# A change to a kernel

A Trainium2 kernel in raw Bass. Each change is traced through the code before it is run; then its result is given, and at the end why.

## The inputs

From the reference program:

~~~python
kernel_name = 'mk_seq_preln_d1_jaxref_r8_38cda3'
_drawn_inputs = setup_inputs
def setup_inputs(seed: int=0):
    np.random.seed(seed)
    _w = jnp.asarray
    def _L0_attn_setup():
        import jax, jax.numpy as jnp
        import numpy as np
        HEADS, D_MODEL, D_V = (16, 128, 64)
        D_K = D_MODEL // HEADS
        key = jax.random.key(seed)
        k1, k2, k3, k4, k5 = jax.random.split(key, 5)
        B, T = (2, 256)
        s = 1.0 / np.sqrt(D_MODEL)
        return {'x': jax.random.normal(k1, (B, T, D_MODEL), dtype=jnp.float32), 'Wq': jax.random.normal(k2, (D_MODEL, HEADS * D_K), dtype=jnp.float32) * s, 'Wk': jax.random.normal(k3, (D_MODEL, HEADS * D_K), dtype=jnp.float32) * s, 'Wv': jax.random.normal(k4, (D_MODEL, HEADS * D_V), dtype=jnp.float32) * s, 'Wo': jax.random.normal(k5, (HEADS * D_V, D_MODEL), dtype=jnp.float32) * (1.0 / np.sqrt(HEADS * D_V))}
    _L0_attn_in = _L0_attn_setup()
    def _L0_ffn_setup():
        import jax, jax.numpy as jnp
        import numpy as np
        NUM_EXPERTS = 8
        EXPERT_CAPACITY = 2.0
        key = jax.random.key(seed)
        k1, k2, k3, k4 = jax.random.split(key, 4)
        B, T, C, H, E = (4, 512, 128, 512, NUM_EXPERTS)
        x = jax.random.normal(k1, (B, T, C), jnp.float32)
        gate_w = jax.random.normal(k2, (C, E), jnp.float32) * 0.02
        w1 = jax.random.normal(k3, (E, C, H), jnp.float32) * 0.02
        w2 = jax.random.normal(k4, (E, H, C), jnp.float32) * 0.02
        return {'x': x, 'gate_w': gate_w, 'w1': w1, 'w2': w2}
    _L0_ffn_in = _L0_ffn_setup()
    _d = {'L0_attn_x': _L0_attn_in['x'], 'L0_attn_Wq': _L0_attn_in['Wq'], 'L0_attn_Wk': _L0_attn_in['Wk'], 'L0_attn_Wv': _L0_attn_in['Wv'], 'L0_attn_Wo': _L0_attn_in['Wo'], 'L0_ffn_gate_w': _L0_ffn_in['gate_w'], 'L0_ffn_w1': _L0_ffn_in['w1'], 'L0_ffn_w2': _L0_ffn_in['w2']}
    _x0 = _d['L0_attn_x']
    _d['L0_attn_x'] = jax.random.normal(jax.random.fold_in(jax.random.key(seed), 1), (16, 256, 128), dtype=_x0.dtype)
    del _x0
    return _d
def setup_inputs(seed=0):
    import zlib
    import numpy as np
    out = dict(_drawn_inputs(seed))
    spreads = {}
    factors = {'L0_ffn_gate_w': 5.358, 'L0_ffn_w1': 4.79, 'L0_ffn_w2': 4.711}
    for name, (base, spread) in spreads.items():
        noise = np.random.default_rng([zlib.crc32(name.encode()), seed]).standard_normal(out[name].shape)
        drawn = base * np.exp(spread * noise) if base else spread * noise
        out[name] = jnp.asarray(drawn.astype(out[name].dtype))
    for name, factor in factors.items():
        out[name] = (out[name] * factor).astype(out[name].dtype)
    return out
~~~

## The kernel

This version passes the check below. Parts that the changes do not touch are left out, as marked.

~~~python
from types import SimpleNamespace
import numpy as np
import concourse.bass as bass
from concourse import mybir
from contextlib import ExitStack
F32 = mybir.dt.float32
F32R = mybir.dt.float32r
BF16 = mybir.dt.bfloat16
ALU = mybir.AluOpType
ACT = mybir.ActivationFunctionType
AX = mybir.AxisListType
P = 128
B, T, D = 16, 256, 128
TB = T // P
H, DK, DV = 16, 8, 64
HG = 4
G = H // HG
ROWS = P // HG
UNITS = B * G
E, FF = 8, 512
CAP = 2 * T // E
HALF = B // 2
ROUNDS = CAP // 8
HC = FF // P
EPS = 1e-5
MASKED = -1e30
RING = 2
def has(index, n):
    return not isinstance(index, int) or 0 <= index < n
def await_count(engine, sem, count):
    if not isinstance(count, int) or count > 0:
        engine.wait_ge(sem, count)
def bcast(ap, axis, n):
    ap = ap.unsqueeze(axis)
    shape = list(ap.shape)
    shape[axis] = n
    return ap.broadcast_to(shape)
def f32(ap):
    return ap.bitcast(F32)
def block_kernel(nc, x, w_q, w_k, w_v, w_o, gate_w, w1, w2, out):
    x_tiles = x.rearrange("b (t p) d -> p (b t) d", p=P)
    out_tiles = out.rearrange("b (t p) d -> p (b t) d", p=P)
    with ExitStack() as ctx:
        def sb(name, shape, dt=F32, scope=ctx):
            return scope.enter_context(nc.sbuf_tensor(name, shape, dt))
        def sem(name, scope=ctx):
            return scope.enter_context(nc.semaphore(name))
# ... lines 48 to 55 left out
        route = routing(nc, sb, sem, gate_logit, ident)
# ... lines 57 to 59 left out
def routing(nc, sb, sem, gate_logit, ident):
# ... lines 61 to 69 left out
    slotT = sb("slotT", [P, TB, B, E])
    slot_no = sb("slot_no", [P, CAP])
    numbered = sem("numbered")
# ... lines 73 to 78 left out
    slotT_ready = sem("slotT_ready")
    SOFT = 5
    SEARCH = 1 + 2 * ROUNDS
    SLOTS = 3
    def shift(dve, half):
        tiles = slice(half * HALF * TB, (half + 1) * HALF * TB)
        nc.vector.tensor_reduce(out=neg_top[:, :], in_=gate_logit[:, tiles, :], axis=AX.X, op=ALU.max,
                                negate=True).then_inc(soft, 1)
        dve.wait_ge(soft, SOFT * half + 1)
        nc.vector.tensor_tensor(weight[:, :, :], gate_logit[:, tiles, :], bcast(neg_top[:, :], 2, E),
                                ALU.add).then_inc(soft, 1)
    def weigh(act, half):
        act.wait_ge(soft, SOFT * half + 2)
        nc.scalar.activation(weight[:, :, :], weight[:, :, :], ACT.Exp).then_inc(weight_done, 1)
    def share(dve, half):
        batches = slice(half * HALF, (half + 1) * HALF)
        dve.wait_ge(weight_done, half + 1)
        nc.vector.tensor_reduce(out=total[:, :], in_=weight[:, :, :], axis=AX.X, op=ALU.add).then_inc(soft, 1)
        dve.wait_ge(soft, SOFT * half + 3)
        nc.vector.reciprocal(total[:, :], total[:, :]).then_inc(soft, 1)
        dve.wait_ge(soft, SOFT * half + 4)
        for tb in range(TB):
            last = nc.vector.tensor_tensor(
                probs[:, tb, batches, :], weight[:, :, :].rearrange("p (b t) e -> p t b e", t=TB)[:, tb, :, :],
                bcast(total[:, :].rearrange("p (b t) -> p t b", t=TB)[:, tb, :], 2, E), ALU.mult)
        last.then_inc(soft, 1)
    def turn_probs(pe, half, bank):
        pe.wait_ge(soft, SOFT * (half + 1))
        for tb in range(TB):
            last = nc.tensor.transpose(
                bank[0:rows, tb * P:(tb + 1) * P],
                probs[:, tb, half * HALF:(half + 1) * HALF, :].rearrange("p b e -> p (b e)"), ident[:, :])
        last.then_inc(probsT_done, 1)
    def start_search(dve, half, bank):
        dve.wait_ge(probsT_done, half + 1)
        nc.vector.tensor_copy(left[:, :], bank[0:rows, 0:T]).then_inc(rounds, 1)
    def search(dve, half, first, end):
        for k in range(first, end):
            dve.wait_ge(rounds, SEARCH * half + 2 * k + 1)
            nc.vector.max(out=top8[:, k, :], in_=left[:, :]).then_inc(rounds, 1)
            dve.wait_ge(rounds, SEARCH * half + 2 * k + 2)
            nc.vector.match_replace(out=left[:, :], in_to_replace=top8[:, k, :], in_values=left[:, :],
                                    imm_value=-1.0).then_inc(rounds, 1)
    def number_slots(dve, half):
        dve.wait_ge(rounds, SEARCH * (half + 1))
        nc.vector.tensor_scalar(taken[:, :], left[:, :], 0.0, None, ALU.is_lt).then_inc(slots_done, 1)
        dve.wait_ge(slots_done, SLOTS * half + 1)
        nc.vector.tensor_tensor_scan(left[:, :], taken[:, :], taken[:, :], 0.0, ALU.add, ALU.max).then_inc(slots_done, 1)
        dve.wait_ge(slots_done, SLOTS * half + 2)
        nc.vector.tensor_tensor(slot_of[:, :], left[:, :], taken[:, :], ALU.mult).then_inc(slots_done, 1)
    def turn_slots(pe, half, bank):
        pe.wait_ge(slots_done, SLOTS * (half + 1))
        for tb in range(TB):
            last = nc.tensor.transpose(bank[:, tb * rows:(tb + 1) * rows], slot_of[:, tb * P:(tb + 1) * P],
                                       ident[0:rows, 0:rows])
        last.then_inc(slotT_done, 1)
    def keep_slots(dve, half, bank):
        dve.wait_ge(slotT_done, half + 1)
        nc.vector.tensor_copy(slotT[:, :, half * HALF:(half + 1) * HALF, :].rearrange("p t b e -> p t (b e)"),
                              bank[:, 0:TB * rows].rearrange("p (t n) -> p t n", t=TB)).then_inc(slotT_ready, 1)
    return SimpleNamespace(probs=probs, slotT=slotT, slot_no=slot_no, numbered=numbered, rounds=rounds,
                           slotT_ready=slotT_ready, SEARCH=SEARCH, shift=shift, weigh=weigh, share=share,
                           turn_probs=turn_probs, start_search=start_search, search=search,
                           number_slots=number_slots, turn_slots=turn_slots, keep_slots=keep_slots)
def attention(nc, x_tiles, w_q, w_k, w_v, w_o, gate_w, w1, w2,
              x_all, xg_hi, xg_lo, gate_logit, ident, w1_raw, w2_sb, experts_loaded, route):
    with ExitStack() as ctx:
        def sb(name, shape, dt=F32):
            return ctx.enter_context(nc.sbuf_tensor(name, shape, dt))
        def ps(name, shape):
            return ctx.enter_context(nc.psum_tensor(name, shape, F32))
        def sem(name):
            return ctx.enter_context(nc.semaphore(name))
# ... lines 152 to 250 left out
        XPART = B // 4
        def batches(engine, batch):
            for b in range(-2, 4):
                batch(b, b % 2)
            with engine.Fori(2, (B - 2) // 2) as pair:
                for k in range(2):
                    batch(pair * 2 + k, k)
            for b in range(B - 2, B + 3):
                batch(b, b % 2)
        block = ctx.enter_context(nc.Block())
        @block.sync
        def _(sp):
            sp.dma_start(x_all[:, 0:XPART * TB, :], x_tiles[:, 0:XPART * TB, :]).then_inc(x_loaded[0], 16)
            sp.dma_start(wqk_raw[:, 0, :], w_q).then_inc(wqk_loaded, 16)
            sp.dma_start(wqk_raw[:, 1, :], w_k).then_inc(wqk_loaded, 16)
            sp.dma_start(wv_raw[:, :], w_v).then_inc(wv_loaded, 16)
            sp.dma_start(wo_sb[:, :, :], w_o.rearrange("(c p) n -> p c n", p=P)).then_inc(wo_loaded, 16)
            sp.dma_start(gate_sb[:, :], gate_w).then_inc(wo_loaded, 16)
            for i in range(1, 4):
                part = slice(i * XPART * TB, (i + 1) * XPART * TB)
                sp.dma_start(x_all[:, part, :], x_tiles[:, part, :]).then_inc(x_loaded[i], 16)
            sp.dma_start(w1_raw[:, :, :], w1.rearrange("e c h -> c e h")).then_inc(experts_loaded, 16)
            sp.dma_start(w2_sb[:, :, :, :], w2.rearrange("e (k p) c -> p e k c", p=P)).then_inc(experts_loaded, 16)
        @block.gpsimd
        def _(pool):
            nc.gpsimd.memset(ident[:, :], 0.0).then_inc(consts, 1)
            nc.gpsimd.memset(ident_bf[:, :], 0.0).then_inc(consts, 1)
            nc.gpsimd.memset(causal[:, :], 0.0).then_inc(consts, 1)
            nc.gpsimd.memset(neg_half[:, :], -0.5)
            nc.gpsimd.memset(eps_sb[:, :], EPS).then_inc(consts, 1)
            pool.wait_ge(consts, 4)
            for m in (ident, ident_bf):
                nc.gpsimd.affine_select(out=m[:, :], in_=m[:, :], compare_op=ALU.not_equal, fill=1.0, base=0,
                                        pattern=[[-1, P]], channel_multiplier=1).then_inc(consts2, 1)
            nc.gpsimd.affine_select(out=causal[:, :], in_=causal[:, :], compare_op=ALU.is_ge, fill=MASKED,
                                    base=0, pattern=[[-1, P]], channel_multiplier=1).then_inc(consts2, 1)
            nc.gpsimd.iota(route.slot_no[:, :], pattern=[[1, CAP]], base=1, channel_multiplier=0,
                           allow_small_or_imprecise_dtypes=True).then_inc(route.numbered, 1)
            pool.wait_ge(lows_ready, 2)
            def batch(b, par):
                for j in range(G):
                    u, r = b * G + j, j % RING
                    if has(u, UNITS):
                        pool.wait_ge(inv0, u + 1)
                        await_count(pool, t_done, (u - 1) * 3)
                        nc.gpsimd.tensor_tensor(
                            probn[r][:, 0:HG * P].rearrange("p (i k) -> p i k", i=HG),
                            prob[r][:, 0:HG * P].rearrange("p (i k) -> p i k", i=HG),
                            bcast(inv[:, r, 0, :], 2, P), ALU.mult).then_inc(normed, 1)
                    if has(u + 2, UNITS):
                        pool.wait_ge(qk_ready, u + 3)
                        await_count(pool, s1_done, u + 1)
                        nc.gpsimd.tensor_tensor(k_diag[r][:, :, :], bcast(f32(kT[r][:, :]), 1, HG),
                                                bcast(own_block[:, :], 2, T), ALU.mult).then_inc(k_ready, 1)
                    if j == 3 and has(b + 2, B):
                        pool.wait_ge(stats1, b + 3)
                        nc.gpsimd.tensor_tensor(var1[:, :], mv1[:, :, 1], eps_sb[:, :], ALU.add).then_inc(var1_done, 1)
                        pool.wait_ge(var1_done, b + 3)
                        nc.gpsimd.tensor_tensor(rstd1[:, :], var1[:, :], neg_half[:, :], ALU.pow).then_inc(rstd1_done, 1)
                    if j == 0 and has(b - 2, B):
                        pool.wait_ge(stats2, b - 1)
                        nc.gpsimd.tensor_tensor(var2[:, :], mv2[:, :, 1], eps_sb[:, :], ALU.add).then_inc(var2_done, 1)
                        pool.wait_ge(var2_done, b - 1)
                        nc.gpsimd.tensor_tensor(rstd2[:, :], var2[:, :], neg_half[:, :], ALU.pow).then_inc(rstd2_done, 1)
                    if has(u, UNITS):
                        pool.wait_ge(inv1, u + 1)
                        nc.gpsimd.tensor_tensor(
                            probn[r][:, HG * P:].rearrange("p (i k) -> p i k", i=HG),
                            prob[r][:, HG * P:].rearrange("p (i k) -> p i k", i=HG),
                            bcast(inv[:, r, 1, :], 2, T), ALU.mult).then_inc(normed, 1)
            batches(pool, batch)
        @block.scalar
        def _(act):
            act.wait_ge(wqk_loaded, 32)
            for w in range(2):
                nc.scalar.activation(wqk_hi[:, w, :, :, :],
                                     bcast(wqk_raw[:, w, :].rearrange("p (h d) -> p h d", h=H), 2, 4),
                                     ACT.Copy, scale=(DK ** -0.5 if w == 0 else 1.0)).then_inc(w_hi, 1)
            act.wait_ge(wv_loaded, 16)
            nc.scalar.activation(wv_hi[:, :], wv_raw[:, :], ACT.Copy).then_inc(w_hi, 1)
            def exps(r, block_, scores, keys, first, done):
                for i in range(HG):
                    last = nc.scalar.activation(
                        prob[r][:, first + i * keys:first + (i + 1) * keys], scores[:, i, :], ACT.Exp,
                        bias=neg_max[:, r, block_, i:i + 1], accum_out=sums[:, r, block_, i:i + 1])
                last.then_inc(done, 1)
            def batch(b, par):
                for j in range(G):
                    u = b * G + j
                    r1, r2, rm = (j + 1) % RING, j % RING, (j + 1) % RING
                    if has(u + 2, UNITS):
                        act.wait_ge(qk_done, u + 3)
                        await_count(act, qk_ready, u + 1)
                        nc.scalar.activation(qk_hi[r2][:, :, :],
                                             misc_ps[(3 * j) % 2][:, :].rearrange("p (a t) -> p a t", a=2),
                                             ACT.Copy).then_inc(qk_hi_done, 1)
                    if has(u + 1, UNITS):
                        act.wait_ge(max0, u + 2)
                        await_count(act, normed, u * 2)
                        exps(r1, 0, s0_ps, P, 0, exp0)
                    if has(u - 1, UNITS):
                        act.wait_ge(t_done, (u - 1) * 3 + 1)
                        await_count(act, ctx_done, u - 2)
                        nc.scalar.activation(probT[rm][:, 0:512], t_ps[rm][:, :], ACT.Copy).then_inc(t_act, 1)
                    if j == 1 and has(b + 1, B):
                        act.wait_ge(xT_done, b + 2)
                        nc.scalar.activation(xT_hi[1 - par][:, :], misc_ps[(3 * j + 1) % 2][:, 0:T],
                                             ACT.Copy).then_inc(xT_hi_done, 1)
                    if has(u + 1, UNITS):
                        act.wait_ge(max1, u + 2)
                        exps(r1, 1, s1_ps, T, HG * P, exp1)
                    if has(u + 2, UNITS):
                        w, q = u + 2, (j + 2) % G
                        vb = par if j < 2 else 1 - par
                        act.wait_ge(v_done, w + 1)
                        await_count(act, ctx_done, w - q - G)
                        nc.scalar.activation(v_sb[vb][:, q % 2, (q // 2) * 512:(q // 2 + 1) * 512],
                                             misc_ps[(3 * j) % 2][:, :], ACT.Copy).then_inc(v_ready, 1)
                    if has(u - 1, UNITS):
                        act.wait_ge(t_done, (u - 1) * 3 + 2)
                        nc.scalar.activation(probT[rm][:, 512:1024], t_ps[1 - rm][:, :], ACT.Copy).then_inc(t_act, 1)
                    if j == 2 and has(b - 2, B):
                        act.wait_ge(xn2_ready, b - 1)
                        nc.scalar.activation(xg_hi[:, bass.ds((b - 2) * TB, TB), :], xn2[:, :, :],
                                             ACT.Copy).then_inc(xg_hi_done, 1)
                    if isinstance(b, int) and (b, j) == (B - 2, 1):
                        route.weigh(act, 0)
            batches(act, batch)
        @block.vector
        def _(dve):
# ... lines 381 to 387 left out
            nc.vector.tensor_tensor(low_diag[:, :, :], low_row[:, :, :, :, :].rearrange("p a i r d -> p a (i r d)"),
                                    bcast(ident[:, :], 1, 2), ALU.mult).then_inc(low_diags, 1)
            dve.wait_ge(low_diags, 1)
            nc.vector.tensor_reduce(out=minus_low[:, :], in_=low_diag[:, :, :], axis=AX.X,
# ... lines 392 to 403 left out
            for w in range(2):
                nc.vector.tensor_copy(wqk_lo[:, w, :, 1:4, :], bcast(f32(wqk_lo[:, w, :, 0, :]), 2, 3)).then_inc(w_lo, 1)
            dve.wait_ge(w_hi, 3)
            nc.vector.tensor_tensor(wv_lo[:, :], wv_raw[:, :], f32(wv_hi[:, :]), ALU.subtract).then_inc(w_lo, 1)
            def norm_stats(src, bn, mv, bn_done, bn_count, stats_done):
                nc.vector.memset(holds_wait[:, :], 0.0)
                for tb in range(TB):
                    last = nc.vector.bn_stats(bn[:, tb, :], src(tb))
                last.then_inc(bn_done, 1)
                dve.wait_ge(bn_done, bn_count)
                nc.vector.memset(holds_wait[:, :], 0.0)
                for tb in range(TB):
                    last = nc.vector.bn_aggr(mv[:, tb, :], bn[:, tb, :])
                last.then_inc(stats_done, 1)
            def norm(dst, src, mv, rstd, done):
                for tb in range(TB):
                    last = nc.vector.tensor_scalar(dst[:, tb, :], src(tb), mv[:, tb, 0:1], rstd[:, tb:tb + 1],
                                                   ALU.subtract, ALU.mult)
                last.then_inc(done, 1)
            def batch(b, par):
                for j in range(G):
# ... lines 425 to 463 left out
                    if has(u - 2, UNITS):
                        cb = par if j >= 2 else 1 - par
                        g = (j - 2) % G
                        dve.wait_ge(ctx_done, u - 1)
                        await_count(dve, wo_done, b - 1 if j >= 2 else b - 2)
                        nc.vector.tensor_copy(ctxT[cb][:, 2 * g:2 * g + 2, :], ctx_ps[:, :, :]).then_inc(ctx_ready, 1)
                    if j == 0 and has(b + 1, B):
# ... lines 471 to 507 left out
            def route_first_half(b, j):
                if (b, j) == (B - 2, 0):
                    dve.wait_ge(gate_ready, HALF)
                    route.shift(dve, 0)
                if (b, j) == (B - 2, 2):
                    route.share(dve, 0)
                if (b, j) == (B - 1, 0):
                    route.start_search(dve, 0, misc_ps[0])
                if b == B - 1 and j > 0:
                    route.search(dve, 0, (j - 1) * ROUNDS // 3, j * ROUNDS // 3)
                if (b, j) == (B, 0):
                    route.number_slots(dve, 0)
                if (b, j) == (B, 1):
                    route.keep_slots(dve, 0, misc_ps[0])
            batches(dve, batch)
        @block.tensor
        def _(pe):
# ... lines 525 to 528 left out
            def split_product(out_, w_h, w_l, x_h, x_l):
                nc.tensor.matmul(out_, w_h, x_h, start=True, stop=False)
                nc.tensor.matmul(out_, w_h, x_l, start=False, stop=False)
                return nc.tensor.matmul(out_, w_l, x_h, start=False, stop=True)
            def wo_product(to, context, tb):
                chunks = H * DV // P
                for c in range(chunks):
                    last = nc.tensor.matmul(to[:, tb * D:(tb + 1) * D], context[:, c, tb * P:(tb + 1) * P],
                                            wo_sb[:, c, :], start=(c == 0), stop=(c == chunks - 1))
                return last
            def batch(b, par):
                for j in range(G):
                    u = b * G + j
                    r1, r2, rm = (j + 1) % RING, j % RING, (j + 1) % RING
                    if has(u + 1, UNITS):
                        pe.wait_ge(k_ready, u + 2)
                        await_count(pe, exp1, u + 1)
                        for i in (0, 2):
                            nc.tensor.matmul(s1_ps[:, i:i + 2, :], qT[r1][:, P:T], k_diag[r1][:, i:i + 2, :],
                                             start=True, stop=False)
                            last = nc.tensor.matmul(s1_ps[:, i:i + 2, P:T], ident_bf[:, :], bcast(causal[:, :], 1, 2),
                                                    start=False, stop=True)
                        last.then_inc(s1_done, 1)
                    if j == 3 and has(b - 1, B):
                        wo_product(misc_ps[(3 * j + 1) % 2], ctxT[1 - par], 1).then_inc(wo_done, 1)
                    if has(u - 1, UNITS):
# ... lines 555 to 558 left out
                        for f in range(2):
                            await_count(pe, *((t_act, w * 2) if f == 0 else (t_dve, w)))
                            t = t_ps[rm if f == 0 else 1 - rm][:, :].rearrange("p (i q) -> p i q", i=2)
                            for i in range(2):
                                nc.tensor.transpose(t[:, i, 0:P], q0[:, 2 * f + i, :], ident[:, :])
                                last = nc.tensor.transpose(t[:, i, P:T], q1[:, 2 * f + i, 0:P], ident[:, :])
                            last.then_inc(t_done, 1)
                    if has(u - 2, UNITS):
                        w, g = u - 2, (j - 2) % G
                        vb = par if j >= 2 else 1 - par
                        pe.wait_ge(t_act, w * 2 + 2)
                        pe.wait_ge(t_dve, w + 1)
# ... lines 571 to 573 left out
                        for pair in range(2):
                            for kb in range(TB):
                                for half in range(2):
                                    i = 2 * pair + half
                                    h = g * HG + i
                                    rhs = (pt[:, i * T:(i + 1) * T] if kb == 0 else
                                           pt[:, HG * T + i * P:HG * T + (i + 1) * P])
                                    last = nc.tensor.matmul(ctx_ps[half * DV:(half + 1) * DV, pair, kb * P:T],
# ... lines 582 to 584 left out
                    if has(u + 2, UNITS):
                        w, q = u + 2, (j + 2) % G
                        xb = par if j < 2 else 1 - par
                        pe.wait_ge(qk_ready, w + 1)
                        toks = slice((q % 2) * P, (q % 2 + 1) * P)
# ... lines 590 to 599 left out
                    if has(u + 2, UNITS):
                        pe.wait_ge(k_ready, u + 3)
                        await_count(pe, exp0, u + 2)
                        nc.tensor.matmul(s0_ps[:, :, :], qT[r2][:, 0:P], k_diag[r2][:, :, 0:P], start=True, stop=False)
                        nc.tensor.matmul(s0_ps[:, :, :], ident_bf[:, :], bcast(causal[:, :], 1, HG),
                                         start=False, stop=True).then_inc(s0_done, 1)
                    if has(u + 3, UNITS):
                        w, g = u + 3, (j + 3) % G
                        xb = par if j < 1 else 1 - par
                        heads = slice(g * HG, (g + 1) * HG)
                        qk_ps = misc_ps[(3 * j + 1) % 2]
                        pe.wait_ge(xT_ready, b + 1 if j < 1 else b + 2)
                        await_count(pe, *[(gate_ready, b - 2), (xT_ready, b + 2 if has(b + 1, B) else B), (x2T_ready, b - 1),
                                          (x1_ready, b)][j])
                        for a in range(2):
                            last = split_product(qk_ps[:, a * T:(a + 1) * T],
                                                 wqk_hi[:, a, heads, :, :].rearrange("p h r d -> p (h r d)"),
                                                 wqk_lo[:, a, heads, :, :].rearrange("p h r d -> p (h r d)"),
                                                 xT_hi[xb][:, :], xT_lo[xb][:, :])
                        last.then_inc(qk_done, 1)
                    extra = misc_ps[(3 * j + 2) % 2]
                    if has(u + 2, UNITS):
                        pe.wait_ge(v_ready, u + 3)
                    if j == 0 and has(b + 1, B):
                        pe.wait_ge(xn1_ready, b + 2)
                        for tb in range(TB):
                            last = nc.tensor.transpose(extra[:, tb * P:(tb + 1) * P], xn1[:, tb, :], ident[:, :])
                        last.then_inc(xT_done, 1)
                    if isinstance(b, int) and (b, j) == (B - 1, 0):
                        pe.wait_ge(x2T_ready, b - 2)
                        pe.wait_ge(x1_ready, b - 1)
                        route.turn_probs(pe, 0, misc_ps[0])
                    if isinstance(b, int) and (b, j) == (B, 1):
                        pe.wait_ge(x1_ready, b - 1)
                        route.turn_slots(pe, 0, misc_ps[0])
                    if j == 1 and has(b - 2, B):
                        pe.wait_ge(xn2_ready, b - 1)
                        await_count(pe, gate_ready, b - 2)
                        for tb in range(TB):
                            last = nc.tensor.transpose(extra[:, tb * P:(tb + 1) * P], xn2[:, tb, :], ident[:, :])
                        last.then_inc(x2T_done, 1)
                    if j == 2 and has(b - 1, B):
                        pe.wait_ge(ctx_ready, b * G)
                        await_count(pe, x2T_ready, b - 1)
                        if isinstance(b, int) and b >= B - 1:
                            pe.wait_ge(*((route.rounds, 1) if b == B - 1 else (route.slotT_ready, 1)))
                        wo_product(extra, ctxT[1 - par], 0)
                    if j == 3 and has(b - 2, B):
                        pe.wait_ge(x2T_ready, b - 1)
                        for tb in range(TB):
                            last = nc.tensor.matmul(extra[:, tb * E:(tb + 1) * E], xn2T[:, tb * P:(tb + 1) * P],
                                                    gate_sb[:, :], start=True, stop=True)
                        last.then_inc(gate_done, 1)
            batches(pe, batch)
def experts(nc, out_tiles, x_all, xg_hi, xg_lo, ident, w1_raw, w2_sb, experts_loaded, route):
    with ExitStack() as ctx:
        def sb(name, shape, dt=F32):
            return ctx.enter_context(nc.sbuf_tensor(name, shape, dt))
        def ps(name, shape):
            return ctx.enter_context(nc.psum_tensor(name, shape, F32))
        def sem(name):
            return ctx.enter_context(nc.semaphore(name))
        TILES = B * TB
        EP = E // 2
        QB = 4
        STEPS = range(-4, B + 6)
        w1_hi = sb("w1_hi", [P, E, FF], F32R)
        w1_lo = sb("w1_lo", [P, E, FF], F32R)
        probs, slotT, slot_no = route.probs, route.slotT, route.slot_no
        pick = [sb(f"pick{r}", [P, TB, E * CAP], F32R) for r in range(RING)]
        xin_hi = [sb(f"xin_hi{r}", [P, E, QB, CAP], F32R) for r in range(RING)]
        xin_lo = [sb(f"xin_lo{r}", [P, E, QB, CAP], F32R) for r in range(RING)]
        hT = [sb(f"hT{r}", [P, 2, HC, QB * CAP]) for r in range(RING)]
        y_sb = [sb(f"y_sb{r}", [P, QB, EP, D]) for r in range(RING)]
        put = [w1_raw[:, r * TB:(r + 1) * TB, :] for r in range(RING)]
        putT = [sb(f"putT{r}", [P, EP, T]) for r in range(RING)]
        pick_hi_ps = ps("pick_hi_ps", [P, E, CAP])
        pick_lo_ps = ps("pick_lo_ps", [P, E, CAP])
        h_ps = [ps(f"h_ps{r}", [P, 2, QB * CAP]) for r in range(RING)]
        y_ps = ps("y_ps", [P, QB, D])
        putT_ps = ps("putT_ps", [P, EP, T])
        out_ps = ps("out_ps", [P, TB, D])
        turned_ps = putT_ps[:, 0:2, :].rearrange("p e t -> p (e t)")
        def picked_ps(b):
            if b < QB and b % 2:
                turned = putT_ps[:, :, :].rearrange("p (a e) (s t) -> p a (e s) t", a=2, s=T // CAP)
                return turned[:, 0, :, :], turned[:, 1, :, :]
            return pick_hi_ps[:, :, :], pick_lo_ps[:, :, :]
        def picked_before(b):
            return b - 1 if b < QB else b
        w1_hi_done = sem("w1_hi_done")
        w1_ready = sem("w1_ready")
        pick_ready = sem("pick_ready")
        pick_done = sem("pick_done")
        xin_hi_ready = sem("xin_hi_ready")
        xin_lo_ready = sem("xin_lo_ready")
        h_done = sem("h_done")
        h_ready = sem("h_ready")
        y_done = sem("y_done")
        y_ready = sem("y_ready")
        put_ready = sem("put_ready")
        putT_done = sem("putT_done")
        putT_ready = sem("putT_ready")
        out_done = sem("out_done")
        out_ready = sem("out_ready")
        stored = sem("stored")
        block = ctx.enter_context(nc.Block())
        @block.sync
        def _(sp):
            with sp.Fori(0, B) as b:
                sp.wait_ge(out_ready, b + 1)
                sp.dma_start(out_tiles[:, bass.ds(b * TB, TB), :], x_all[:, bass.ds(b * TB, TB), :]).then_inc(stored, 16)
            sp.wait_ge(stored, 16 * B)
        @block.gpsimd
        def _(pool):
            pool.wait_ge(experts_loaded, 32)
            for ep in range(EP):
                pair = slice(2 * ep, 2 * ep + 2)
                pool.wait_ge(w1_hi_done, ep + 1)
                nc.gpsimd.tensor_tensor(w1_lo[:, pair, :], w1_raw[:, pair, :], f32(w1_hi[:, pair, :]),
                                        ALU.subtract).then_inc(w1_ready, 1)
        @block.scalar
        def _(act):
            act.wait_ge(experts_loaded, 32)
            for n in STEPS:
                b = n + 4
                if has(b, EP):
                    pair = slice(2 * b, 2 * b + 2)
                    nc.scalar.activation(w1_hi[:, pair, :], w1_raw[:, pair, :], ACT.Copy).then_inc(w1_hi_done, 1)
                if has(b, B):
                    act.wait_ge(pick_done, b + 1)
                    await_count(act, h_done, (b // QB - 1) * 16)
                    nc.scalar.activation(xin_hi[b // QB % RING][:, :, b % QB, :], picked_ps(b)[0],
                                         ACT.Copy).then_inc(xin_hi_ready, 1)
                if has(n, B):
                    await_count(act, y_done, n - 1)
                    for k in range(4):
                        act.wait_ge(h_done, 4 * n + k + 1)
                        nc.scalar.activation(hT[n % RING][:, k // 2, 2 * (k % 2):2 * (k % 2) + 2, :],
                                             h_ps[k % 2][:, :, :], ACT.Gelu).then_inc(h_ready, 1)
                if n == 0:
                    route.weigh(act, 1)
                b = n - 5
                if has(b, B):
                    act.wait_ge(putT_done, b + 1)
                    await_count(act, out_done, b - 1)
                    nc.scalar.activation(putT[b % RING][:, :, :], putT_ps[:, :, :], ACT.Copy).then_inc(putT_ready, 1)
        @block.vector
        def _(dve):
            dve.wait_ge(route.slotT_ready, 1)
            dve.wait_ge(route.numbered, 1)
            def picks(b):
                if has(b, B):
                    await_count(dve, pick_done, b - 1)
                    for tb in range(TB):
                        last = nc.vector.tensor_tensor(
                            pick[b % RING][:, tb, :].rearrange("p (e s) -> p e s", e=E),
                            bcast(slot_no[:, :], 1, E), bcast(slotT[:, tb, b, :], 2, CAP), ALU.is_equal)
                    last.then_inc(pick_ready, 1)
            def route_second_half(n):
                if n == -1:
                    route.shift(dve, 1)
                if n == 0:
                    route.share(dve, 1)
                if n == 1:
                    route.start_search(dve, 1, turned_ps)
                    route.search(dve, 1, 0, ROUNDS // 2)
                if n == 2:
                    route.search(dve, 1, ROUNDS // 2, ROUNDS)
                    route.number_slots(dve, 1)
                if n == 3:
                    route.keep_slots(dve, 1, turned_ps)
                    dve.wait_ge(route.slotT_ready, 2)
            picks(0)
            for n in STEPS:
                if n != 3:
                    picks(n + 5)
                b = n + 4
                if has(b, B):
                    dve.wait_ge(pick_done, b + 1)
                    await_count(dve, h_done, (b // QB - 1) * 16)
                    nc.vector.tensor_copy(xin_lo[b // QB % RING][:, :, b % QB, :], picked_ps(b)[1]).then_inc(xin_lo_ready, 1)
                m = n - 1
                if has(m, B):
                    dve.wait_ge(y_done, m + 1)
                    await_count(dve, out_done, (m // QB - 1) * QB)
                    nc.vector.tensor_copy(y_sb[m // QB % RING][:, :, m % EP, :], y_ps[:, :, :]).then_inc(y_ready, 1)
                b = n - 4
                if has(b, B):
                    if b == 0:
                        dve.wait_ge(w1_ready, EP)
                        dve.wait_ge(w1_hi_done, EP)
                    await_count(dve, putT_done, b - 1)
                    for tb in range(TB):
                        for e in range(E):
                            last = nc.vector.tensor_scalar(
                                put[b % RING][:, tb, e * CAP:(e + 1) * CAP], slot_no[:, :],
                                slotT[:, tb, b, e:e + 1], probs[:, tb, b, e:e + 1], ALU.is_equal, ALU.mult)
                    last.then_inc(put_ready, 1)
                route_second_half(n)
                if n == 3:
                    picks(n + 5)
                b = n - 6
                if has(b, B):
                    dve.wait_ge(out_done, b + 1)
                    nc.vector.tensor_tensor(x_all[:, b * TB:(b + 1) * TB, :], out_ps[:, :, :],
                                            x_all[:, b * TB:(b + 1) * TB, :], ALU.add).then_inc(out_ready, 1)
        @block.tensor
        def _(pe):
            for n in STEPS:
                b = n + 4
                if has(b, B):
                    pe.wait_ge(pick_ready, b + 1)
                    await_count(pe, xin_hi_ready, picked_before(b))
                    await_count(pe, xin_lo_ready, picked_before(b))
                    for part, to in zip((xg_hi, xg_lo), picked_ps(b)):
                        for tb in range(TB):
                            last = nc.tensor.matmul(to, part[:, b * TB + tb, :], pick[b % RING][:, tb, :],
                                                    start=(tb == 0), stop=(tb == TB - 1))
                    last.then_inc(pick_done, 1)
                if has(n, B):
                    if n < EP:
                        pe.wait_ge(w1_ready, n + 1)
                    quarter = n // QB
                    pe.wait_ge(xin_hi_ready, (quarter + 1) * QB)
                    pe.wait_ge(xin_lo_ready, (quarter + 1) * QB)
                    for k in range(4):
                        e = 2 * (n % EP) + k // 2
                        await_count(pe, h_ready, 4 * n + k - 1)
                        for c in range(2):
                            hidden = slice((2 * (k % 2) + c) * P, (2 * (k % 2) + c + 1) * P)
                            xh = xin_hi[quarter % RING][:, e, :, :].rearrange("p b s -> p (b s)")
                            xl = xin_lo[quarter % RING][:, e, :, :].rearrange("p b s -> p (b s)")
                            to = h_ps[k % 2][:, c, :]
                            nc.tensor.matmul(to, w1_hi[:, e, hidden], xh, start=True, stop=False)
                            nc.tensor.matmul(to, w1_hi[:, e, hidden], xl, start=False, stop=False)
                            last = nc.tensor.matmul(to, w1_lo[:, e, hidden], xh, start=False, stop=True)
                        last.then_inc(h_done, 1)
                m = n - 1
                if has(m, B):
                    pe.wait_ge(h_ready, 4 * (m + 1))
                    await_count(pe, y_ready, m)
                    for q in range(QB):
                        for c in range(HC):
                            for half in range(2):
                                last = nc.tensor.matmul(y_ps[half * CAP:(half + 1) * CAP, q, :],
                                                        hT[m % RING][:, half, c, q * CAP:(q + 1) * CAP],
                                                        w2_sb[:, 2 * (m % EP) + half, c, :],
                                                        start=(c == 0), stop=(c == HC - 1))
                    last.then_inc(y_done, 1)
                if n == 0:
                    route.turn_probs(pe, 1, turned_ps)
                if n == 2:
                    route.turn_slots(pe, 1, turned_ps)
                b = n - 5
                if has(b, B):
                    if b == 0:
                        pe.wait_ge(route.slotT_ready, 2)
                    pe.wait_ge(put_ready, b + 1)
                    await_count(pe, putT_ready, b)
                    for ep in range(EP):
                        for tb in range(TB):
                            last = nc.tensor.transpose(putT_ps[:, ep, tb * P:(tb + 1) * P],
                                                       put[b % RING][:, tb, ep * P:(ep + 1) * P], ident[:, :])
                    last.then_inc(putT_done, 1)
                b = n - 6
                if has(b, B):
                    pe.wait_ge(putT_ready, b + 1)
                    pe.wait_ge(y_ready, (b // QB + 1) * EP)
                    await_count(pe, out_ready, b)
                    for tb in range(TB):
                        for ep in range(EP):
                            last = nc.tensor.matmul(out_ps[:, tb, :], putT[b % RING][:, ep, tb * P:(tb + 1) * P],
                                                    y_sb[b // QB % RING][:, b % QB, ep, :],
                                                    start=(ep == 0), stop=(ep == EP - 1))
                    last.then_inc(out_done, 1)
INPUTS = ["L0_attn_x", "L0_attn_Wq", "L0_attn_Wk", "L0_attn_Wv", "L0_attn_Wo",
          "L0_ffn_gate_w", "L0_ffn_w1", "L0_ffn_w2"]
def kernel(**inputs):
    import concourse.bacc as bacc
    from concourse.bass_utils import run_bass_kernel_spmd
    nc = bacc.Bacc("TRN2", target_bir_lowering=False, num_devices=1)
    arrays, aps = {}, []
    for name in INPUTS:
        a = np.ascontiguousarray(inputs[name])
        arrays[f"in_{name}"] = a
        aps.append(nc.dram_tensor(f"in_{name}", a.shape, mybir.dt.from_np(a.dtype), kind="ExternalInput").ap())
    result = nc.dram_tensor("out_0", [B, T, D], F32, kind="ExternalOutput").ap()
    block_kernel(nc, *aps, result)
    r = run_bass_kernel_spmd(nc, [arrays], core_ids=[0])
    return r.results[0]["out_0"]
~~~

## The check

Each version is built for the chip and then run in the instruction-level simulator with its race detector on. The run must end, and the outputs must be finite and agree with the reference within bounds. A version can fail by a data race, a semaphore race, a deadlock, NaN or inf, wrong values, a read of memory that it has not written, or a refusal by the build. The simulator fills memory that was never written with NaN and refuses most reads of bytes that still belong to an earlier tile. The race detector takes semaphore waits and drains, with what follows from them, as order. Queue order serves between TensorE's matmuls and transposes, except in the row-tile case below; on another engine it does not order a compute instruction's write after an earlier compute instruction's read, whatever the distance. It also counts as data races, when nothing orders them, two engines on one PSUM bank and 32-partition quadrant, reads included; two matmuls from different row tiles of one tiling mode into one bank and quadrant; and two Pool instructions in which different Q7 cores both read or both write the same 16 partitions, the cores being counted from each operand's start partition. A wait on an engine's compute instruction covers its earlier compute instructions. Most reads of SBUF or PSUM bytes last written under another tensor's name are refused, padding included.

## Change 1, to the kernel above

~~~diff
--- before.py
+++ after.py
@@ -659,7 +659,6 @@
             return ctx.enter_context(nc.psum_tensor(name, shape, F32))
         def sem(name):
             return ctx.enter_context(nc.semaphore(name))
-        TILES = B * TB
         EP = E // 2
         QB = 4
         STEPS = range(-4, B + 6)
@@ -679,7 +678,6 @@
         y_ps = ps("y_ps", [P, QB, D])
         putT_ps = ps("putT_ps", [P, EP, T])
         out_ps = ps("out_ps", [P, TB, D])
-        turned_ps = putT_ps[:, 0:2, :].rearrange("p e t -> p (e t)")
         def picked_ps(b):
             if b < QB and b % 2:
                 turned = putT_ps[:, :, :].rearrange("p (a e) (s t) -> p a (e s) t", a=2, s=T // CAP)
@@ -690,6 +688,7 @@
         w1_hi_done = sem("w1_hi_done")
         w1_ready = sem("w1_ready")
         pick_ready = sem("pick_ready")
+        pick_rest_ready = sem("pick_rest_ready")
         pick_done = sem("pick_done")
         xin_hi_ready = sem("xin_hi_ready")
         xin_lo_ready = sem("xin_lo_ready")
@@ -712,8 +711,18 @@
             sp.wait_ge(stored, 16 * B)
         @block.gpsimd
         def _(pool):
+            pool.wait_ge(route.slotT_ready, 1)
+            pool.wait_ge(route.numbered, 1)
+            def pick_rest(b):
+                if has(b, QB):
+                    await_count(pool, pick_done, b - 1)
+                    nc.gpsimd.tensor_tensor(
+                        pick[b % RING][:, 1, :].rearrange("p (e s) -> p e s", e=E),
+                        bcast(slot_no[:, :], 1, E), bcast(slotT[:, 1, b, :], 2, CAP), ALU.is_equal).then_inc(pick_rest_ready, 1)
+            pick_rest(0)
             pool.wait_ge(experts_loaded, 32)
             for ep in range(EP):
+                pick_rest(ep + 1)
                 pair = slice(2 * ep, 2 * ep + 2)
                 pool.wait_ge(w1_hi_done, ep + 1)
                 nc.gpsimd.tensor_tensor(w1_lo[:, pair, :], w1_raw[:, pair, :], f32(w1_hi[:, pair, :]),
@@ -726,6 +735,8 @@
                 if has(b, EP):
                     pair = slice(2 * b, 2 * b + 2)
                     nc.scalar.activation(w1_hi[:, pair, :], w1_raw[:, pair, :], ACT.Copy).then_inc(w1_hi_done, 1)
+                if b == 0:
+                    route.weigh(act, 1)
                 if has(b, B):
                     act.wait_ge(pick_done, b + 1)
                     await_count(act, h_done, (b // QB - 1) * 16)
@@ -737,8 +748,6 @@
                         act.wait_ge(h_done, 4 * n + k + 1)
                         nc.scalar.activation(hT[n % RING][:, k // 2, 2 * (k % 2):2 * (k % 2) + 2, :],
                                              h_ps[k % 2][:, :, :], ACT.Gelu).then_inc(h_ready, 1)
-                if n == 0:
-                    route.weigh(act, 1)
                 b = n - 5
                 if has(b, B):
                     act.wait_ge(putT_done, b + 1)
@@ -751,34 +760,33 @@
             def picks(b):
                 if has(b, B):
                     await_count(dve, pick_done, b - 1)
-                    for tb in range(TB):
+                    for tb in range(TB if b >= QB else 1):
                         last = nc.vector.tensor_tensor(
                             pick[b % RING][:, tb, :].rearrange("p (e s) -> p e s", e=E),
                             bcast(slot_no[:, :], 1, E), bcast(slotT[:, tb, b, :], 2, CAP), ALU.is_equal)
                     last.then_inc(pick_ready, 1)
             def route_second_half(n):
-                if n == -1:
-                    route.shift(dve, 1)
+                if n == -3:
+                    route.share(dve, 1)
                 if n == 0:
-                    route.share(dve, 1)
+                    route.start_search(dve, 1, out_ps[:, :, :].rearrange("p t d -> p (t d)"))
+                    route.search(dve, 1, 0, ROUNDS // 2)
                 if n == 1:
-                    route.start_search(dve, 1, turned_ps)
-                    route.search(dve, 1, 0, ROUNDS // 2)
-                if n == 2:
                     route.search(dve, 1, ROUNDS // 2, ROUNDS)
                     route.number_slots(dve, 1)
-                if n == 3:
-                    route.keep_slots(dve, 1, turned_ps)
+                if n == 2:
+                    route.keep_slots(dve, 1, out_ps[:, :, :].rearrange("p t d -> p (t d)"))
                     dve.wait_ge(route.slotT_ready, 2)
             picks(0)
+            route.shift(dve, 1)
             for n in STEPS:
-                if n != 3:
-                    picks(n + 5)
+                picks(n + 5)
                 b = n + 4
                 if has(b, B):
                     dve.wait_ge(pick_done, b + 1)
                     await_count(dve, h_done, (b // QB - 1) * 16)
                     nc.vector.tensor_copy(xin_lo[b // QB % RING][:, :, b % QB, :], picked_ps(b)[1]).then_inc(xin_lo_ready, 1)
+                route_second_half(n)
                 m = n - 1
                 if has(m, B):
                     dve.wait_ge(y_done, m + 1)
@@ -796,9 +804,6 @@
                                 put[b % RING][:, tb, e * CAP:(e + 1) * CAP], slot_no[:, :],
                                 slotT[:, tb, b, e:e + 1], probs[:, tb, b, e:e + 1], ALU.is_equal, ALU.mult)
                     last.then_inc(put_ready, 1)
-                route_second_half(n)
-                if n == 3:
-                    picks(n + 5)
                 b = n - 6
                 if has(b, B):
                     dve.wait_ge(out_done, b + 1)
@@ -810,6 +815,8 @@
                 b = n + 4
                 if has(b, B):
                     pe.wait_ge(pick_ready, b + 1)
+                    if has(b, QB):
+                        pe.wait_ge(pick_rest_ready, b + 1)
                     await_count(pe, xin_hi_ready, picked_before(b))
                     await_count(pe, xin_lo_ready, picked_before(b))
                     for part, to in zip((xg_hi, xg_lo), picked_ps(b)):
@@ -817,6 +824,8 @@
                             last = nc.tensor.matmul(to, part[:, b * TB + tb, :], pick[b % RING][:, tb, :],
                                                     start=(tb == 0), stop=(tb == TB - 1))
                     last.then_inc(pick_done, 1)
+                if n == -1:
+                    route.turn_probs(pe, 1, out_ps[:, :, :].rearrange("p t d -> p (t d)"))
                 if has(n, B):
                     if n < EP:
                         pe.wait_ge(w1_ready, n + 1)
@@ -835,6 +844,8 @@
                             nc.tensor.matmul(to, w1_hi[:, e, hidden], xl, start=False, stop=False)
                             last = nc.tensor.matmul(to, w1_lo[:, e, hidden], xh, start=False, stop=True)
                         last.then_inc(h_done, 1)
+                if n == 2:
+                    route.turn_slots(pe, 1, out_ps[:, :, :].rearrange("p t d -> p (t d)"))
                 m = n - 1
                 if has(m, B):
                     pe.wait_ge(h_ready, 4 * (m + 1))
@@ -847,14 +858,8 @@
                                                         w2_sb[:, 2 * (m % EP) + half, c, :],
                                                         start=(c == 0), stop=(c == HC - 1))
                     last.then_inc(y_done, 1)
-                if n == 0:
-                    route.turn_probs(pe, 1, turned_ps)
-                if n == 2:
-                    route.turn_slots(pe, 1, turned_ps)
                 b = n - 5
                 if has(b, B):
-                    if b == 0:
-                        pe.wait_ge(route.slotT_ready, 2)
                     pe.wait_ge(put_ready, b + 1)
                     await_count(pe, putT_ready, b)
                     for ep in range(EP):
@@ -867,6 +872,8 @@
                     pe.wait_ge(putT_ready, b + 1)
                     pe.wait_ge(y_ready, (b // QB + 1) * EP)
                     await_count(pe, out_ready, b)
+                    if b == 0:
+                        pe.wait_ge(route.slotT_ready, 2)
                     for tb in range(TB):
                         for ep in range(EP):
                             last = nc.tensor.matmul(out_ps[:, tb, :], putT[b % RING][:, ep, tb * P:(tb + 1) * P],
~~~

### Trace

1. Hunks in order.
- `TILES` and the `turned_ps` view of `putT_ps` are removed; semaphore `pick_rest_ready` is added.
- Pool gains `slotT_ready`/`numbered` waits and `pick_rest(b)`, b=0..3, writing `pick[b % 2][:, 1, :]`.
- ACT's `route.weigh(act, 1)` moves from n=0 to n=-4.
- DVE `picks` writes only tb=0 for b<4. `shift` moves before the loop, `share` to n=-3, the search to n=0 and 1, and `keep_slots` to n=2. These sit before the `y_sb` copy and use `out_ps`. `picks(8)` moves to the top of n=3.
- PE waits on `pick_rest_ready`. `turn_probs` moves to n=-1 and `turn_slots` before y at n=2, both into `out_ps`. The `slotT_ready >= 2` wait moves from the first putT transposes to the first out matmuls.

2. Removed names. `TILES` has no use in the printed `experts`. `turned_ps` was used in the two DVE calls and two PE calls, all replaced; the `turned` in `picked_ps` is a local of its own. No dangling name.

3. New Pool instruction: is it legal? Output is F32R in SBUF, as is `w1_lo` from Pool. Inputs are `slot_no` and `slotT` in SBUF, broadcast by zero steps on free dims, with dim 0 at 128 partitions. No PSUM operand. `ALU.is_equal` on Pool is the one new feature; the Trainium skill does not list Pool's comparisons, but it describes elementwise work there as ordinary code on the cores. No printed rule refuses it. All operands start at partition 0, so the cores keep their own 16 partitions.

4. `pick` ordering, first trips. Pool b=0 and b=1 have counts -1 and 0, hence no wait. These are the first writes of the slots. b=2 waits `pick_done >= 1`: PE has finished reading slot 0 for batch 0, and PE had itself waited for `pick_rest_ready >= 1`. b=3 waits 2. DVE writes tb=0 while Pool writes tb=1, which are disjoint bytes. PE b waits `pick_ready >= b+1` and `pick_rest_ready >= b+1`, so both halves are there.
Hand-over: DVE `picks(4)` writes both halves of slot 0 after `pick_done >= 3`; PE's batch 2 followed `pick_rest_ready >= 3`, so Pool's write precedes. `picks(5)` follows through 4. The ordering is transitive.

5. Can Pool's interleaving deadlock? Pool runs pick_rest(0), `experts_loaded`, pick_rest(1), w1_lo 0 (`w1_hi_done` 1), pick_rest(2) (`pick_done` 1), w1_lo 1 (`w1_hi_done` 2), pick_rest(3) (`pick_done` 2), w1_lo 2 (3), w1_lo 3 (4). ACT gives `w1_hi_done` 1 first, then weigh (`soft >= 7`), then xin_hi(0) on `pick_done` 1, which needs only pick_rest(0). `w1_hi_done` 2 comes at n=-3 before ACT's wait on `pick_done` 2. `pick_done` 2 needs pick_rest(1), already issued. `pick_done` 4 needs pick_rest(3), which lies behind w1_lo 1 alone. `w1_hi_done` 4 follows xin_hi(2) on `pick_done` 3. No cycle.

6. Softmax counts. After half 0, `soft` is 5. `shift(dve, 1)` takes it to 6 and 7 (waiting 6 between), before any loop wait on DVE. ACT weigh waits 7 and gives `weight_done` 2. DVE at n=-3 waits `weight_done >= 2`, then takes `soft` to 8, 9, 10. PE at n=-1 waits 10. The chain is forward only.

7. Is `gate_logit` settled when `shift` runs this early? Its writer is in left-out lines. The printed waits before `shift` are `slotT_ready >= 1` and `numbered`, neither of which reaches the last gate copies near b=B+1. Formerly `pick_done` waits also lay between. What remains is the end of attention's `nc.Block()`. The original code already needs that boundary to be a full completion point: ACT writes `w1_hi` into space allocated after attention's stack closes, guarded only by `experts_loaded`, a DMA count. A boundary that makes ACT's write safe after other engines' attention accesses has drained those engines, DVE included. This is an inference from the printed code, and some doubt stays with it.

8. `out_ps` as scratch: size and bank. It is [128, 2, 128] fp32, 256 columns. `turn_probs` writes 64 partitions × 256, and `start_search` reads exactly that. `turn_slots` writes 128 × 128 and `keep_slots` reads exactly that. Banks: pick 2, h 2, y 1, putT 2, total 7; `out_ps` is a half bank in the eighth, with no neighbour. So no other tensor's PE writes meet DVE's reads there.
Ordering: start_search follows `probsT_done` 2. `turn_slots` follows `slots_done` 6, whose DVE increment covers the earlier copy. `keep_slots` follows `slotT_done` 2. The first out matmul at n=6 waits `slotT_ready >= 2`, placed before the tb loop. Closed on each side.

9. `putT_ps` after its wait was removed. At n=5 the transposes write banks last read as `picked_ps(3)`. PE at b=4 waited for both xin counts at `picked_before(4)`=4, so batch 3's readers are done. No routing data lives there any more, so nothing needs the dropped wait.

10. Search progress. DVE n=0: picks(5) (`pick_done` 4), xin_lo(4) (`pick_done` 5 from PE's n=0 start), then `probsT_done` 2 from PE's n=-1. `rounds`: SEARCH=17, so half 1 starts at 17, the copy gives 18, and k=0 waits 18. k=0..3 end at 26; at n=1, k=4 waits 17+9=26; the end is 34, and `number_slots` waits 34. `slots_done` goes 4, 5, 6.
PE n=2: batch 6 needs `pick_ready` 7 and xin counts 6, all from DVE and ACT at n=1 or earlier; then h; then turn_slots waits 6 from DVE n=1, ahead of the y copy there. That DVE part needs only `pick_done` 6 from PE's n=1 start. PE's y for m=1 waits `y_ready` 1, from DVE n=1 after the search, needing `y_done` 1 from PE n=1. Fine.
DVE n=2: keep_slots waits for PE's turn_slots, which follows h n=2; h needs ACT's `h_ready` up to 10, and ACT n=2 needs `y_done` 1 and `pick_done` 7, both earlier. Then y copy m=1 waits `y_done` 2, which PE issues after turn_slots without needing DVE n=2's y copy. No cycle.

11. Same-engine reads on DVE. `picks(8)` at n=3 reads second-half `slotT` after the explicit `slotT_ready >= 2` at n=2; its pick slot waits `pick_done` 7. picks(7) at n=2 reads first-half bytes only, and Pool reads b<4, disjoint from keep_slots' writes. `probs` second half is read by put from b=8; `probsT_done >= 2` follows PE's `soft >= 10`, so the writes are ordered.

12. PE neighbours. turn_slots contracts 64 rows starting at partition 0; nothing else is open in that bank, and it touches no h or y bank. Each out group later starts with `start=(ep == 0)`, so leftover bits do not matter.

13. Weighing: no fault was found. The riskiest new access is the reuse of `out_ps`, closed by `slots_done` 6 and by `pe.wait_ge(route.slotT_ready, 2)` before the first out matmul. Residual doubt lies with the early `shift` across the block boundary and `is_equal` on Pool. The forecast is that it passes.

Verdict before the run: it passes the check (chance of passing: 86 in 100).

### Result

The version was refused by the build.

~~~text
AssertionError: tensor_tensor on nc.gpsimd: is_equal with in0 dt.float32, in1 dt.float32 and out dt.float32r has no Pool-engine datapath: with a floating-point out the Pool engine runs only pow, or add, subtract and mult on floating-point inputs (neuron-cc: NCC_IBIR766 "the Pool engine only supports pow/add/subtract/mult for float TensorTensor", or NCC_IXCG966 / NCC_IXCG083 when in0 is a 32- or 64-bit integer); use nc.vector.tensor_tensor
  line 59, in block_kernel: experts(nc, out_tiles, x_all, xg_hi, xg_lo, ident, w1_raw, w2_sb, experts_loaded, route)
  line 712, in experts: @block.gpsimd
  line 722, in _: pick_rest(0)
  line 719, in pick_rest: nc.gpsimd.tensor_tensor(
~~~

## Trying a fix

The fault is the item left open in steps 3 and 13: `ALU.is_equal` on Pool. The message refuses it at line 719, reached from `pick_rest(0)` at line 722, for float32 inputs and a float32r output; with a floating-point output Pool runs only pow, add, subtract and mult. The comparison belongs on Vector, for both token blocks.

~~~diff
--- before.py
+++ after.py
@@ -689,5 +689,4 @@
         w1_ready = sem("w1_ready")
         pick_ready = sem("pick_ready")
-        pick_rest_ready = sem("pick_rest_ready")
         pick_done = sem("pick_done")
         xin_hi_ready = sem("xin_hi_ready")
@@ -712,16 +711,6 @@
         @block.gpsimd
         def _(pool):
-            pool.wait_ge(route.slotT_ready, 1)
-            pool.wait_ge(route.numbered, 1)
-            def pick_rest(b):
-                if has(b, QB):
-                    await_count(pool, pick_done, b - 1)
-                    nc.gpsimd.tensor_tensor(
-                        pick[b % RING][:, 1, :].rearrange("p (e s) -> p e s", e=E),
-                        bcast(slot_no[:, :], 1, E), bcast(slotT[:, 1, b, :], 2, CAP), ALU.is_equal).then_inc(pick_rest_ready, 1)
-            pick_rest(0)
             pool.wait_ge(experts_loaded, 32)
             for ep in range(EP):
-                pick_rest(ep + 1)
                 pair = slice(2 * ep, 2 * ep + 2)
                 pool.wait_ge(w1_hi_done, ep + 1)
@@ -761,5 +750,5 @@
                 if has(b, B):
                     await_count(dve, pick_done, b - 1)
-                    for tb in range(TB if b >= QB else 1):
+                    for tb in range(TB):
                         last = nc.vector.tensor_tensor(
                             pick[b % RING][:, tb, :].rearrange("p (e s) -> p e s", e=E),
@@ -816,6 +805,4 @@
                 if has(b, B):
                     pe.wait_ge(pick_ready, b + 1)
-                    if has(b, QB):
-                        pe.wait_ge(pick_rest_ready, b + 1)
                     await_count(pe, xin_hi_ready, picked_before(b))
                     await_count(pe, xin_lo_ready, picked_before(b))
~~~

Vector again writes both blocks of every `pick` before `pick_ready`, with the instruction form it already used, so the refused instruction and its semaphore are gone. The early softmax, the search in `out_ps` and the moved waits remain. Their counts, `soft` 10, `rounds` 34 and `slots_done` 6, run forward. The remaining risk is a fault that the refusal hid, above all `shift` reading `gate_logit` soon after the attention block ends. A pass is likely. Chance of passing: 88 in 100.

The patched version passed the check.

The run confirms that with `picks` writing both blocks on VectorE the version builds and passes, early `shift` and `out_ps` reuse included; it was not run on a chip. The patch cures the fault for the check, since the refused instruction is gone. It gives up one part of the change: Pool's share of `pick` for the first four batches, beside VectorE. No other printed Pool `tensor_tensor` needs mending.

## Why change 1 failed

The rule comes from the build's message: a Pool `tensor_tensor` is judged by its ALU operation together with its dtypes, and a comparison that writes floating point has no datapath there. Before the change the lines were protected by their engine: `picks` issued this comparison for both token blocks as `nc.vector.tensor_tensor`, while the printed Pool `tensor_tensor` calls used `ALU.mult`, `ALU.add`, `ALU.pow` and `ALU.subtract`.

On a chip. The build refuses this version, so no program exists and nothing reaches a chip.

The trace in hindsight. Step 3 reached the instruction and closed it wrongly: "No printed rule refuses it." It took that as permission, and carried over the `F32R` output of `w1_lo` although that instruction uses `ALU.subtract`. The code did give a warning: comparisons on Pool appear there only in `affine_select`, a different instruction. That made `is_equal` an open question on which the forecast hung, and step 13 listed it only as residual doubt.

Step 5 has two slips. `pick_done` 1 needs `picks(0)` from VectorE as well as `pick_rest(0)`, and `pick_rest(3)` lies behind both the first and second `w1_lo` instructions, not "w1_lo 1 alone". Neither makes a cycle.

The recounts in steps 8 and 10 hold: seven banks beside `out_ps`, and `rounds` ending at 34. The early `shift`, the other doubt of step 13, stayed in the patched version, which passed; the writes of `gate_logit` that it follows are in left-out lines.

To carry over. When elementwise work moves from VectorE to Pool, check the ALU operation together with the input and output dtypes: by this message, a Pool `tensor_tensor` with a floating-point output takes only pow, or add, subtract and mult on floating-point inputs. An operation that no existing Pool `tensor_tensor` in the kernel uses is an open question, not a closed one.
